# A change to a kernel

A Trainium2 kernel in raw Bass. Each change is traced through the code before it is run; then its result is given, and at the end why.

## The inputs

The reference program's inputs, by name, type and shape:

~~~text
L0_attn_a_hidden_states: float32 [4, 256, 512]
L0_attn_a_w_attn: float32 [512, 1536]
L0_attn_a_b_attn: float32 [1536]
L0_attn_a_w_proj: float32 [512, 512]
L0_attn_a_b_proj: float32 [512]
L0_attn_b_w_gate: float32 [1376, 512]
L0_attn_b_w_up: float32 [1376, 512]
L0_attn_b_w_down: float32 [512, 1376]
L0_ffn_gate_w: float32 [513, 3]
L0_ffn_gate_b: float32 [3]
L0_ffn_w1: float32 [3, 512, 512]
L0_ffn_b1: float32 [3, 512]
L0_ffn_w2: float32 [3, 512, 512]
L0_ffn_b2: float32 [3, 512]
~~~

## The kernel

This version passes the check below. Parts that the changes do not touch are left out, as marked.

~~~python
from contextlib import ExitStack
from typing import NamedTuple
import numpy as np
import concourse.bass as bass
from concourse import mybir
F32 = mybir.dt.float32
F32R = mybir.dt.float32r
BF16 = mybir.dt.bfloat16
U16 = mybir.dt.uint16
I32 = mybir.dt.int32
ALU = mybir.AluOpType
ACT = mybir.ActivationFunctionType
AX = mybir.AxisListType
P = 128
NEG = -1.0e30
EPS = 1e-5
# ... lines 17 to 22 stand in the diff
class Signal:
    def __init__(self, sem, per, base=0):
        self.sem, self.per, self.base = sem, per, base
    def count(self, step, k):
        return (self.base + step) * self.per + k
    def later(self, steps):
        return Signal(self.sem, self.per, self.base + steps)
def need(eng, signal, step, k):
    if signal.count(step, k) > 0:
        eng.wait_ge(signal.sem, signal.count(step, k))
# ... lines 33 to 91 left out
def alibi_slopes(n):
    base = 2 ** (-2 ** (-(np.log2(n) - 3)))
    return (base ** np.arange(1, n + 1, dtype=np.float32)).astype(np.float32)
def bf16_parts(a, n):
    out = []
    for _ in range(n):
        top = (a.astype(np.float32).view(np.uint32) & 0xFFFF0000).view(np.float32)
        out.append((top.view(np.uint32) >> 16).astype(np.uint16))
        a = a - top.astype(np.float64)
    return out
def alibi_rows(H, S):
    ramp = alibi_slopes(H).astype(np.float64)[:, None] * np.arange(S, dtype=np.float64)[None, :]
    one = np.full((H, S), 0x3F80, np.uint16)
    k_rows, q_rows = [], []
    for kp, qp in zip(bf16_parts(ramp, BIAS_PARTS), bf16_parts(-ramp, BIAS_PARTS)):
# ... lines 107 to 112 stand in the diff
    turned = np.arange(D).reshape(2, H // 2, HD).transpose(0, 2, 1).reshape(D)
    return np.concatenate([turned, D + turned, 2 * D + np.arange(D)])
def build(nc, x_in, w_attn, b_attn, w_proj, b_proj, w_gate, w_up, w_down,
          gate_w, gate_b, w1_in, b1_in, w2_in, b2_in, k_alibi, q_alibi, out):
    B, S, D = x_in.shape
    H = k_alibi.shape[1]
    HD = D // H
    KC = D // P
    T = B * S // P
    TB = S // P
# ... lines 123 to 125 left out
    IM = I // D * D
    IT = I - IM
    G = 4
    NG = H // G
    HT = D // P
# ... lines 131 to 136 stand in the diff
    AIM = KEEP - LADDER // 2
    VISION = int(S * 0.3)
    GROUPS = ((0, B - 2), (B - 2, B))
    assert TB == 2 and D == 512 and B >= 4
    with ExitStack() as ctx:
        def sem(name):
            return ctx.enter_context(nc.semaphore(name))
        def sig(name, per):
            return Signal(sem(name), per)
        SIZE = {F32: 4, F32R: 4, I32: 4, BF16: 2, U16: 2}
        at = [32 * ((nc.sbuf_base + 31) // 32)]
        def sb(name, shape, dt, offset=None):
            n = SIZE[dt]
            for s in shape[1:]:
                n *= s
            if offset is None:
                offset = at[0]
                at[0] += 32 * ((n + 31) // 32)
                assert at[0] <= nc.sbuf_usable_end, (name, at[0])
            assert offset + n <= nc.sbuf_usable_end, (name, offset + n)
            return nc.alloc_sbuf_tensor_at(name, shape, dt, offset=offset)
        x_sb = sb("x_sb", [P, T, D], F32)
        ident = sb("ident", [P, P], F32)
        ident16 = sb("ident16", [P, P], BF16)
# ... lines 161 to 182 left out
        b2_at = at[0]
# ... lines 184 to 212 left out
        arena = at[0]
        W = 4 * KC * D * E
        LATE = 2 * W
        FFN_AT = LATE + W
        FFN_SIZE = 41344
        G_AT = FFN_AT + FFN_SIZE
        H_AT = G_AT + W
        assert arena + H_AT + W <= nc.sbuf_usable_end, arena + H_AT + W - nc.sbuf_usable_end
# ... lines 221 to 228 stand in the diff
        wproj_at = at[0]
        wproj_raw = sb("wproj_raw", [P, KC, D], F32)
# ... lines 231 to 253 stand in the diff
        rstd = sb("rstd", [P, TB], F32)
        assert at[0] <= arena + H_AT, (at[0] - arena, H_AT)
        wqkv_hi = sb("wqkv_hi", [P, 3, KC, D], F32R, arena + H_AT)
        oT_hi = sb("oT_hi", [P, TB, KC, P], F32R, arena + H_AT + W)
        bias_v = sb("bias_v", [P, D], F32, b2_at)
# ... lines 259 to 266 left out
        at[0] = arena + FFN_AT
# ... lines 268 to 270 left out
        past_hT = at[0]
# ... lines 272 to 275 left out
        assert at[0] <= arena + G_AT
        at[0] = past_hT
# ... lines 278 to 283 left out
        assert at[0] <= arena + G_AT, at[0] - arena - G_AT
# ... lines 285 to 296 left out
        at[0] = arena + H_AT + MAIN
# ... lines 298 to 300 left out
        at[0] = arena + W + MAIN
# ... lines 302 to 304 left out
        assert at[0] <= arena + 2 * W
        def size_rows(n):
            return (mlp_s_main, mlp_size_main) if n % 2 == 1 else (mlp_s_next, mlp_size_next)
        def turned(n):
            if n % 3 == 2:
                return hT_hi_third[:, :, :], hT_lo_third[:, :, :], hT_all_third[:, :, :]
            return hT_hi[:, n % 3], hT_lo[:, n % 3], hT_all[:, n % 3]
# ... lines 312 to 318 stand in the diff
        bias_out, bias_rows = sem("bias_out"), sem("bias_rows")
        qk_bias_in, bias_v_in = sem("qk_bias_in"), sem("bias_v_in")
        stat = sig("stat", 2 * TB)
        rstd_ok = sig("rstd_ok", 2)
        h_ok = sig("h_ok", TB)
# ... lines 324 to 337 left out
        GHALF = NG // 2
        s_ps = sig("s_ps", NG)
        max_ok = sig("max_ok", 2 * NG)
        nm_cut = sig("nm_cut", 4)
        nmT_ps = sig("nmT_ps", 1)
        nmT_ok = sig("nmT_ok", 1)
# ... lines 344 to 349 stand in the diff
        rden_ok = sig("rden_ok", NG)
        norm_ok = sig("norm_ok", NG)
        oT_ps = sig("oT_ps", TB)
        oT_ok = sig("oT_ok", TB)
        oT_low = sig("oT_low", TB)
        y_ps = sig("y_ps", TB)
        x_add = sig("x_add", TB)
        norm2 = NormSignals(stat=sig("norm_stat", 2), rstd=sig("norm_rstd", 3))
        norm3, norm4 = norm2.later(T), norm2.later(2 * T)
# ... lines 359 to 385 left out
        cuts = nc.dram_tensor("cuts", (2, 2, 3, D // 2, S), BF16, kind="Internal").ap()
# ... lines 387 to 389 left out
        slot = [ps[:, 0:3, :], ps[:, 3:6, :]]
# ... lines 391 to 406 left out
        def send_rows(eng, b, half, side):
            stack = (qst, kst)[side]
            hs = slice(half * H // 2, (half + 1) * H // 2)
            for t, term in enumerate(TERMS):
                eng.dma_start(stack[t:TROWS:len(TERMS), hs, :],
# ... lines 412 to 417 left out
        block = ctx.enter_context(nc.Block())
        @block.sync
        def _(sp):
# ... lines 421 to 425 left out
            sp.dma_start(qk_bias[:, :, :], b_attn[0:2 * D].rearrange("(p s m) -> p s m", s=2, p=P)).then_inc(qk_bias_in, 16)
            load_part(1)
            sp.dma_start(bias_cols[0:D // NBIAS, :], b_proj.rearrange("(p n) -> p n", n=NBIAS)).then_inc(bias_in, 16)
            sp.dma_start(bias_cols[D // NBIAS:P, :], b1_in.rearrange("e (p n) -> (e p) n", n=NBIAS)
                         ).then_inc(bias_in, 16)
# ... lines 431 to 438 stand in the diff
            sp.wait_ge(bias_zero, 2)
            for i in range(3):
                sp.dma_start(bias_proj[32 * i:32 * i + 1, :], bias_cuts[i:i + 1, 0:D]).then_inc(bias_rows, 16)
                sp.dma_start(bias1[32 * i:32 * i + 1, :, :].rearrange("a e n -> a (e n)"),
                             bias_cuts[i:i + 1, D:]).then_inc(bias_rows, 16)
# ... lines 444 to 455 left out
            def send_maxima(b):
                need(sp, nmT_ok, b, 1)
                for m in range(MAX_PARTS):
                    sp.dma_start(qst[SROWS + m:SROWS + m + 1, :, :],
                                 nmaxT[m * H:(m + 1) * H, :]).then_inc(nm_in.sem, 16)
# ... lines 461 to 463 left out
            def load_wide(w_in, main, end, here):
                w = w_in.rearrange("(c p) n -> p c n", p=P)
                sp.dma_start(main[:, :, :], w[:, :, 0:IM]).then_inc(here, 16)
                sp.dma_start(end[:, :, :], w[:, :, IM:I]).then_inc(here, 16)
            write_cuts(0, 0)
# ... lines 469 to 474 stand in the diff
            sp.dma_start(wproj_raw[:, :, :], w_proj.rearrange("(c p) n -> p c n", p=P)).then_inc(wproj_in, 16)
            for b in range(B - 1):
                write_cuts(b + 1, 0)
                send_maxima(b)
                write_cuts(b + 1, 1)
# ... lines 480 to 508 left out
        @block.gpsimd
        def _(pool):
            nc.gpsimd.memset(ident[:, :], 0.0).then_inc(ident_ok, 1)
            nc.gpsimd.memset(neg_half[:, :], -0.5).then_inc(ident_ok, 1)
            pool.wait_ge(ident_ok, 2)
            nc.gpsimd.affine_select(out=ident[:, :], in_=ident[:, :], compare_op=ALU.not_equal, fill=1.0,
                                    base=0, pattern=[[-1, P]], channel_multiplier=1).then_inc(ident_ok, 1)
# ... lines 516 to 522 stand in the diff
                for s in range(3):
                    for e in range(E):
                        nc.gpsimd.memset(rank_of[:, s, e:e + 1], float(s - (2, 1, 0)[e])).then_inc(ranks_set, 1)
# ... lines 526 to 541 stand in the diff
                for i in range(BITS):
                    nc.gpsimd.memset(bits[:, i:i + 1], 1 << (BITS - 1 - i)).then_inc(bits_set, 1)
            def ln(b):
                need(pool, stat, b, 2 * TB)
                nc.gpsimd.tensor_scalar(spread[:, :], moments[:, :, 1], EPS, None, ALU.add).then_inc(rstd_ok.sem, 1)
                need(pool, rstd_ok, b, 1)
                nc.gpsimd.tensor_tensor(rstd[:, :], spread[:, :], neg_half[:, :], ALU.pow).then_inc(rstd_ok.sem, 1)
            def cut(b):
                for k, f in enumerate(turned_order(b)):
                    side, pair = f % 2, f // 2
                    need(pool, part2, b, k + 1)
                    r = resid[:, k % 2, :].rearrange("p (h t) -> p h t", h=2)
# ... lines 554 to 559 stand in the diff
                nc.gpsimd.tensor_scalar(ln_spread[:, :], ln_moments[:, t, 1:2], EPS, None,
                                        ALU.add).then_inc(norm.rstd.sem, 1)
                need(pool, norm.rstd, t, 1)
                nc.gpsimd.tensor_tensor(ln_rstd[:, t:t + 1], ln_spread[:, :], neg_half[:, 0:1],
                                        ALU.pow).then_inc(norm.rstd.sem, 1)
                need(pool, norm.rstd, t, 2)
                nc.gpsimd.tensor_scalar(ln_shift[:, t:t + 1], ln_moments[:, t, 0:1], -1.0, ln_rstd[:, t:t + 1],
                                        ALU.mult, ALU.mult).then_inc(norm.rstd.sem, 1)
            def scale_route(norm, route, k):
# ... lines 569 to 575 left out
                nc.gpsimd.tensor_tensor(logits_n[:, ts, :], logits[:, ts, :],
                                        ln_rstd[:, ts].unsqueeze(2).broadcast_to([P, (last - first) * TB, E]),
# ... lines 578 to 582 left out
                    last = nc.gpsimd.tensor_tensor(low[:, e, c], raw[:, e, c], high[:, e, c].bitcast(F32),
                                                   ALU.subtract)
                last.then_inc(w_low.sem, 1)
            ln(0)
            need(pool, h_ok, 0, TB)
# ... lines 588 to 602 stand in the diff
                need(pool, mlp.hT, n, 2)
                high, low, whole = turned(n)
                nc.gpsimd.tensor_tensor(low, whole, high.bitcast(F32), ALU.subtract).then_inc(mlp.hT_low.sem, 1)
            for n in range(T - 2):
                norm_rstd(norm3, n)
            mlp_low(0)
            norm_rstd(norm3, T - 2)
            mlp_low(1)
            mlp_low(2)
            norm_rstd(norm3, T - 1)
            for n in range(T):
                if n >= 1:
                    norm_rstd(norm4, n - 1)
# ... lines 616 to 621 left out
            norm_rstd(norm4, T - 1)
            scale_route(norm4, route2, 1)
        @block.scalar
        def _(act):
# ... lines 626 to 638 left out
            def maxima(b):
                need(act, nmT_ps, b, 1)
                nc.scalar.copy(nmaxT[0:MAX_PARTS * H, :],
                               maxima_bank[0:MAX_PARTS * H, 0:S]).then_inc(nmT_ok.sem, 1)
            def first_part(b, f):
# ... lines 644 to 648 left out
                for i in range(2):
                    last = nc.scalar.activation(parts[:, side, pair, 0, i, :], turn_bank(b, f)[:, i * S:(i + 1) * S],
                                                ACT.Identity, bias=qk_bias[:, side, 2 * pair + i:2 * pair + i + 1])
# ... lines 652 to 663 left out
                nc.scalar.mul(gate_mean[:, :], gate_sum[:, :], -1.0 / D).then_inc(gate_ok, 1)
                act.wait_ge(gate_ok, E + 1)
                for e in range(E):
                    nc.scalar.activation(gate_v[:, 0:D, e], gate_v[:, 0:D, e], ACT.Identity,
                                         bias=gate_mean[:, e:e + 1]).then_inc(gate_ok, 1)
# ... lines 669 to 677 stand in the diff
                    if b >= 1 and g == 5:
                        magnitudes(norm2, route1, (b - 1) * TB)
                if b == B - 1:
                    for n in range(2):
                        normal_row(norm2, n, ffn1.row)
                    ffn_turned(ffn1, 0, FIRST_HT_BANK)
                if b >= 1:
                    magnitudes(norm2, route1, (b - 1) * TB + 1)
# ... lines 686 to 720 left out
            nc.scalar.mul(qk_bias[:, 0, :], qk_bias[:, 0, :], SCALE).then_inc(qk_bias_scaled, 1)
# ... lines 722 to 735 left out
            for b in range(B - 1):
                if b == 1:
                    act.wait_ge(wproj_in, 16)
# ... lines 739 to 766 left out
            def ffn_act(ffn, norm, route, weights, ending):
                for n in range(1, T + 2):
# ... lines 769 to 779 left out
                    if n == 1:
                        weights()
# ... lines 782 to 812 left out
            normal_row(norm2, 2, ffn1.row)
            need(act, y_ps, B - 1, TB)
            second_weights(w2_first, 0, (0, 1))
            ffn_act(ffn1, norm2, route1, lambda: second_weights(w2_first, 0, (2,)), to_mlp)
# ... lines 817 to 868 left out
        @block.vector
        def _(dve):
# ... lines 871 to 876 left out
            def ln_rows(b):
                need(dve, rstd_ok, b, 2)
                need(dve, hT_ps, b - 1, TB)
                for j in range(TB):
                    nc.vector.tensor_scalar(h_sb[:, j, :], x_sb[:, b * TB + j, :], moments[:, j, 0:1],
                                            rstd[:, j:j + 1], ALU.subtract, ALU.mult).then_inc(h_ok.sem, 1)
            def turned_rows_low(b, j):
                need(dve, hT_ok, b, j + 1)
                at_j = slice(j * P, (j + 1) * P)
                nc.vector.tensor_tensor(rowsT_lo[:, :, at_j], row_banks(b)[j].rearrange("p (c t) -> p c t", c=KC),
# ... lines 887 to 906 left out
            def residue(b, f):
# ... lines 908 to 912 left out
                for i in range(2):
                    last = nc.vector.scalar_tensor_tensor(
                        out=resid[:, k % 2, i * S:(i + 1) * S], in0=turn_bank(b, f)[:, i * S:(i + 1) * S],
                        scalar=qk_bias[:, side, 2 * pair + i:2 * pair + i + 1], in1=parts[:, side, pair, 0, i, :],
                        op0=ALU.add, op1=ALU.subtract)
                last.then_inc(res1.sem, 1)
            def maxima(b, between):
                for g in range(NG):
                    need(dve, s_ps, b, g + 1)
                    sl = slot[g % 2]
                    nc.vector.tensor_reduce(nmax[:, 0, g * G:(g + 1) * G],
                                            sl[:, 0, :].rearrange("p (h k) -> p h k", h=G),
                                            AX.X, ALU.max, negate=True).then_inc(max_ok.sem, 1)
                    nc.vector.tensor_reduce(nmax[:, 1, g * G:(g + 1) * G],
                                            sl[:, 1:3, :].rearrange("p s (h k) -> p (s h) k", h=2),
                                            AX.X, ALU.max, negate=True).then_inc(max_ok.sem, 1)
                    between(g)
                need(dve, max_ok, b, 2 * NG)
# ... lines 931 to 939 left out
            def attend(b):
                def normalise(g):
                    need(dve, oTr_ps, b, g + 1)
                    o = work[g % 2][:, S:2 * S].rearrange("p (j h e) -> p j h e", j=TB, h=G)
# ... lines 944 to 947 left out
                    nc.vector.tensor_tensor(
                        o_tok[:, :, g * G * HD:(g + 1) * G * HD].rearrange("p j (h d) -> p j h d", h=G),
                        o[:, :, :, 0:HD], scale.broadcast_to([P, TB, G, HD]), ALU.mult).then_inc(norm_ok.sem, 1)
                for g in range(NG):
                    need(dve, pv_ps, b, g + 1)
                    nc.vector.tensor_copy(outT[:, g % 2, :], work[g % 2][:, 0:S]).then_inc(outT_ok.sem, 1)
                    if g >= 1:
                        normalise(g - 1)
                    if b >= 1 and g < 2:
                        norm_stats(norm2, (b - 1) * TB + g)
                    if b == B - 1:
                        if g == 2:
                            router.scores()
# ... lines 961 to 964 left out
                        elif g == 5:
                            router.weights()
# ... lines 967 to 980 left out
                normalise(NG - 1)
# ... lines 982 to 1003 left out
            def cut_biases():
                dve.wait_ge(bias_in, 32)
# ... lines 1006 to 1040 left out
            def early(g):
# ... lines 1042 to 1064 left out
            for b in range(B - 1):
                maxima(b, early if b == 0 else lambda g: steady(b, g))
# ... lines 1067 to 1073 left out
            class Router:
# ... lines 1075 to 1094 left out
                def scores(self):
                    nb, nt, row, link, post = self.nb, self.nt, self.row, self.link, self.post
                    tt, ts = nc.vector.tensor_tensor, nc.vector.tensor_scalar
                    need(dve, self.group.taken, 0, 1)
                    vis, text_ = row(1, nb), row(1, 2 * nb)[:, nb:2 * nb]
                    ahead = row(1, (2 + E) * nb)[:, 2 * nb:].rearrange("p (b e) -> p b e", b=nb)
                    link(ts(row(2, nb), vis, 1.0 / (VISION * D), 1e-8, ALU.mult, ALU.add))
                    link(nc.vector.reciprocal(row(3, nb), row(2, nb)))
                    link(nc.vector.scalar_tensor_tensor(out=row(4, nb), in0=text_, scalar=1.0 / ((S - VISION) * D),
                                                        in1=row(3, nb), op0=ALU.mult, op1=ALU.mult))
                    rg = row(5, nb * E).rearrange("p (b e) -> p b e", b=nb)
                    link(tt(rg, row(4, nb).unsqueeze(2).broadcast_to([P, nb, E]),
                            gate_v[:, D:D + 1, :].broadcast_to([P, nb, E]), ALU.mult))
                    link(tt(rg, rg, gate_bias[:, :].unsqueeze(1).broadcast_to([P, nb, E]), ALU.add))
                    self.token = row(6, nb * E).rearrange("p (b e) -> p b e", b=nb)
                    post(tt(self.token, ahead, rg, ALU.add))
                    need(dve, self.group.scaled, 0, 2)
                    link(tt(self.tiles(7), logits_n[:, self.t0:self.t1, :].rearrange("p (b j) e -> p b j e", b=nb),
                            rg.unsqueeze(2).broadcast_to([P, nb, TB, E]), ALU.add))
                    lg = row(7, nt * E).rearrange("p (t e) -> p t e", t=nt)
                    link(nc.vector.tensor_reduce(row(8, nt), lg, AX.X, ALU.max))
                    tt(row(0, nt * E).rearrange("p (t e) -> p t e", t=nt), lg,
                       row(8, nt).unsqueeze(2).broadcast_to([P, nt, E]),
                       ALU.subtract).then_inc(self.group.shifted.sem, 1)
                def ranks(self):
# ... lines 1120 to 1124 left out
                    post(tt(first_beats, token[:, :, 0:1].broadcast_to([P, nb, 2]), token[:, :, 1:3], ALU.is_ge))
                    link(tt(second_beats, token[:, :, 1], token[:, :, 2], ALU.is_ge))
# ... lines 1127 to 1132 left out
                    link(tt(self.has, rank.unsqueeze(1).broadcast_to([P, 3, nb, E]),
                            rank_of[:, :, :].unsqueeze(2).broadcast_to([P, 3, nb, E]), ALU.is_equal))
# ... lines 1135 to 1137 left out
                def weights(self):
# ... lines 1139 to 1153 left out
                    link(tt(top, top, inverse.unsqueeze(1).broadcast_to([P, 2, nt]), ALU.mult))
                    shares = [coef[:, t0:t1, :].rearrange("p (b j) e -> p b j e", b=nb), self.tiles(16)]
                    for s in range(2):
                        for j in range(TB):
                            (post if j < TB - 1 else link)(
                                tt(shares[s][:, :, j, :], top[:, s, j::TB].unsqueeze(2).broadcast_to([P, nb, E]),
                                   self.has[:, s, :, :], ALU.mult))
                def middle_weights(self):
# ... lines 1162 to 1165 left out
                    for s, out_expert in ((0, 0), (1, 2)):
                        post(tt(coef_mid[:, s, t0:t1].rearrange("p (b j) -> p b j", b=nb), shares[0][:, :, :, 1],
                                self.has[:, 2, :, out_expert].unsqueeze(2).broadcast_to([P, nb, TB]), ALU.mult))
# ... lines 1169 to 1250 left out
            def ffn_dve(ffn, route, after, weights, ending):
                router = Router(route, 1, HT_BANK, 0)
                for n in range(1, T + 2):
# ... lines 1254 to 1263 left out
                    if n == 1:
                        weights()
# ... lines 1266 to 1273 left out
                    if n == 3:
                        router.scores()
                        router.ranks()
                    elif n == 4:
                        router.weights()
# ... lines 1279 to 1289 left out
            for j in range(TB):
                x_plus(B - 1, j)
                need(dve, x_add, B - 1, j + 1)
                norm_stats(norm2, (B - 1) * TB + j)
# ... lines 1294 to 1296 left out
            def search(n):
# ... lines 1298 to 1314 left out
                link(nc.vector.tensor_scalar(mlp_flag[:, :], size[:, :], threshold[:, :], None, ALU.is_ge, ALU.add,
# ... lines 1316 to 1337 left out
            def search_bits(n):
# ... lines 1339 to 1341 left out
                with dve.Fori(0, BITS) as bit:
# ... lines 1343 to 1348 left out
                    nc.vector.tensor_scalar(mlp_flag[:, :], size[:, :], cut_try[:, :].bitcast(F32), None,
                                            ALU.is_ge, ALU.add, accum_out=cut_count[:, :]).then_inc(mlp.slow.sem, 1)
                    after(2)
                    nc.vector.scalar_tensor_tensor(out=cut_add[:, :], in0=cut_count[:, :], scalar=float(KEEP),
                                                   in1=bits[:, bass.ds(bit, 1)], op0=ALU.is_ge,
# ... lines 1354 to 1365 left out
                link(nc.vector.tensor_scalar(mlp_flag[:, :], size[:, :], cut, None,
                                             ALU.is_ge, ALU.add, accum_out=cut_count[:, :]))
# ... lines 1368 to 1373 left out
                link(nc.vector.scalar_tensor_tensor(out=mlp_flag[:, :], in0=size[:, :], scalar=cut,
                                                    in1=mlp_flag[:, :], op0=ALU.is_ge, op1=ALU.subtract))
# ... lines 1376 to 1404 left out
            for n in range(T):
# ... lines 1406 to 1421 left out
                if n == T - 3:
                    router.scores()
                    router.ranks()
                elif n == T - 2:
                    router.weights()
# ... lines 1427 to 1431 left out
        @block.tensor
        def _(pe):
            def turn_rows(b):
                need(pe, h_ok, b, TB)
                for j in range(TB):
# ... lines 1437 to 1440 left out
                    for c in range(KC):
                        m = nc.tensor.transpose(row_banks(b)[j][:, c * P:(c + 1) * P],
                                                h_sb[:, j, c * P:(c + 1) * P], ident[:, :])
                    m.then_inc(hT_ps.sem, 1)
            projections = [(hT_ok, wqkv_high, rowsT_hi, wqkv_hi), (hT_ok, wqkv_low, rowsT_hi, wqkv_lo),
                           (hT_low, wqkv_high, rowsT_lo, wqkv_hi)]
            def value(b, j):
                if b >= 1 and j == 0:
                    need(pe, norm_ok, b - 1, NG - 1)
# ... lines 1450 to 1460 left out
            def turned_part(b, f):
# ... lines 1462 to 1466 left out
                for m in range(2):
                    columns = slice((2 * pair + m) * P, (2 * pair + m + 1) * P)
                    for i, (rows_there, weight_there, rows, weight) in enumerate(projections):
# ... lines 1470 to 1472 left out
                        for c in range(KC):
                            last = nc.tensor.matmul(turn_bank(b, f)[:, m * S:(m + 1) * S], weight[:, side, c, columns],
# ... lines 1475 to 1491 left out
            def diagonal(mask, n):
                return mask[:, :].unsqueeze(1).broadcast_to([P, n, P])
            def scores(b, g):
                if g % GHALF == 0:
                    need(pe, scat[g // GHALF], b, scat[g // GHALF].per)
                sl = slot[g % 2]
                if g >= 2:
                    need(pe, max_ok, b, 2 * (g - 1))
                nc.tensor.matmul(sl[:, 0, :].rearrange("p (h k) -> p h k", h=G), ident16[:, :], diagonal(maskS, G),
                                 start=True, stop=False, skip_group_check=True)
                for s in range(2):
                    nc.tensor.matmul(sl[:, 1 + s, :].rearrange("p (h k) -> p h k", h=2)[:, :, P:S], ident16[:, :],
                                     diagonal(maskS, 2), start=True, stop=False, skip_group_check=True)
                for i in range(G):
                    h = g * G + i
                    nc.tensor.matmul(sl[:, 0, i * P:(i + 1) * P], qst[0:SROWS, h, 0:P],
                                     kst[0:SROWS, h, 0:P], start=False, stop=True, skip_group_check=True)
                    m = nc.tensor.matmul(sl[:, 1 + i // 2, (i % 2) * S:(i % 2 + 1) * S],
                                         qst[0:SROWS, h, P:S], kst[0:SROWS, h, :],
                                         start=False, stop=True, skip_group_check=True)
                m.then_inc(s_ps.sem, 1)
            def maxima(b):
                need(pe, nm_cut, b, 4)
                for j in range(TB):
                    m = nc.tensor.transpose(maxima_bank[0:MAX_PARTS * H, j * P:(j + 1) * P],
                                            nmax_p[:, j, :, :].rearrange("p m h -> p (m h)"), ident16[:, :])
                m.then_inc(nmT_ps.sem, 1)
            def scores_t(b, g):
                sl = slot[g % 2]
                if g == 0:
                    need(pe, nmT_ok, b, 1)
                elif g == 1:
# ... lines 1524 to 1554 stand in the diff
                need(pe, outT_ok, b, g + 1)
                for j in range(TB):
                    m = nc.tensor.transpose(work[g % 2][:, S + j * P:S + (j + 1) * P],
                                            outT[:, g % 2, j * P:(j + 1) * P], ident[:, :])
                m.then_inc(oTr_ps.sem, 1)
            def route_sums(route, k, bank, column):
# ... lines 1561 to 1566 left out
                nc.tensor.matmul(part[:, 0:nb], vision[:, :], first, start=True, stop=True, skip_group_check=True)
                nc.tensor.matmul(part[:, nb:2 * nb], text[:, :], first, start=True, stop=False,
                                 skip_group_check=True)
                nc.tensor.matmul(part[:, nb:2 * nb], ones32[:, :], second, start=False, stop=True,
                                 skip_group_check=True)
                nc.tensor.matmul(part[:, 2 * nb:], first_row[:, :], logits_n[:, first_b * TB:last_b * TB:2, :],
                                 start=True, stop=True, skip_group_check=True
# ... lines 1574 to 1633 left out
            def ffn_pe(ffn, route, w1, w2, use, bank_free, ending):
                for n in range(1, T + 2):
# ... lines 1636 to 1645 left out
                    if n >= 2:
                        ffn_back(ffn, w2, use, n - 2)
                    if n < T:
                        ffn_front(ffn, route, w1, use, n)
                    if n == 2:
# ... lines 1651 to 1664 stand in the diff
                            need(pe, res1, 1, n + 3)
# ... lines 1666 to 1675 stand in the diff
            turn_rows(0)
            for f in turned_order(0):
                turned_part(0, f)
            for j in range(TB):
                value(0, j)
# ... lines 1681 to 1687 stand in the diff
            scores(0, 2)
            turned_part(1, 2)
            scores(0, 3)
            scores(0, 4)
            turned_part(1, 3)
            for g in (5, 6, 7):
                scores(0, g)
# ... lines 1695 to 1697 left out
            for b in range(1, B - 1):
                value(b, 0)
                scores(b, 1)
                pe.wait_ge(norm_ok.sem, norm_ok.count(b - 1, NG))
                turn_heads(b - 1, 0, work[1])
                scores(b, 2)
# ... lines 1704 to 1706 left out
                scores(b, 3)
                turn_rows(b + 1)
                scores(b, 4)
                scores(b, 5)
                turned_part(b + 1, 0)
                scores(b, 6)
                turned_part(b + 1, 1)
                scores(b, 7)
# ... lines 1715 to 1722 left out
            scores(B - 1, 1)
            pe.wait_ge(norm_ok.sem, norm_ok.count(B - 2, NG))
            turn_heads(B - 2, 0, work[1])
            scores(B - 1, 2)
# ... lines 1727 to 1729 left out
            scores(B - 1, 3)
            scores(B - 1, 4)
            pe.wait_ge(v_out.sem, v_out.count(B - 1, TB))
            route_sums(route1, 0, 7, 0)
            for g in (5, 6, 7):
                scores(B - 1, g)
# ... lines 1736 to 1741 left out
            need(pe, norm_ok, B - 1, NG)
# ... lines 1743 to 1777 left out
            def check(n):
# ... lines 1779 to 1782 left out
                nc.tensor.matmul(check_ps, failed[:, :], ones32[:, 0:1], start=True, stop=True,
                                 skip_group_check=True).then_inc(mlp.check.sem, 1)
# ... lines 1785 to 1845 left out
_INS = ["L0_attn_a_hidden_states", "L0_attn_a_w_attn", "L0_attn_a_b_attn", "L0_attn_a_w_proj", "L0_attn_a_b_proj",
# ... lines 1847 to 1849 left out
def kernel(**inputs):
# ... lines 1851 to 1853 left out
    arrays = {f"in_{name}": np.ascontiguousarray(inputs[name].T if name in _TURNED else inputs[name])
              for name in _INS}
    B, S, D = arrays["in_" + _INS[0]].shape
    H = 32
    arrays["k_alibi"], arrays["q_alibi"] = alibi_rows(H, S)
    for name in ("L0_attn_a_w_attn", "L0_attn_a_b_attn"):
        arrays["in_" + name] = np.ascontiguousarray(arrays["in_" + name][..., attention_columns(H, D)])
    bias = arrays["in_L0_attn_a_b_attn"]
    arrays["in_L0_attn_a_b_attn"] = np.concatenate([bias[:2 * D].reshape(-1, P).T.reshape(-1), bias[2 * D:]])
    args = [nc.dram_tensor(n, a.shape, mybir.dt.from_np(a.dtype), kind="ExternalInput").ap()
            for n, a in arrays.items()]
    out = nc.dram_tensor("out", (B, S, D), F32, kind="ExternalOutput").ap()
# ... lines 1866 to 1868 left out
~~~

## The check

Each version is built for the chip and then run in the instruction-level simulator with its race detector on. The run must end, and the outputs must be finite and agree with the reference within bounds. A version can fail by a data race, a semaphore race, a deadlock, NaN or inf, wrong values, a read of memory that it has not written, or a refusal by the build. The simulator fills memory that was never written with NaN and refuses most reads of bytes that still belong to an earlier tile.

## Change 1, to the kernel above

~~~diff
--- before.py
+++ after.py
@@ -17,6 +17,7 @@
 TERMS = [(0, 0), (0, 1), (0, 2), (1, 0), (1, 1), (2, 0)]
 BIAS_PARTS = 4
 MAX_PARTS = 3
+BLOCK = 16
 FIRST_GUESS = 0.78
 STEPS = (0.0011, 0.0011, 0.0010, 0.0008, 0.0006)
 LADDER = 8
@@ -107,6 +108,11 @@
         k_rows += [kp, one]
         q_rows += [one, qp]
     k_rows += [one] * MAX_PARTS
+    q_rows += [0 * one] * MAX_PARTS
+    block = np.arange(S) // BLOCK
+    for i in range(S // BLOCK - 1):
+        k_rows.append(np.broadcast_to(bf16_parts(np.where(block > i, NEG, 0.0), 1)[0], (H, S)))
+        q_rows.append(np.broadcast_to(bf16_parts(np.where(block == i, 1.0, 0.0), 1)[0], (H, S)))
     return np.stack(k_rows), np.stack(q_rows)
 def attention_columns(H, D):
     HD = D // H
@@ -131,6 +137,7 @@
     TROWS = len(TERMS) * HD
     SROWS = TROWS + 2 * BIAS_PARTS
     MROWS = SROWS + MAX_PARTS
+    AROWS = MROWS + S // BLOCK - 1
     SCALE = 1.0 / HD
     KEEP = I - I // 2
     BITS = 31
@@ -221,8 +228,8 @@
         wqkv_at = at[0]
         wqkv_raw = sb("wqkv_raw", [P, 3, KC, D], F32)
         wqkv_lo = sb("wqkv_lo", [P, 3, KC, D], F32R, wqkv_at)
-        qk_bias = sb("qk_bias", [P, 2, HT], F32)
-        at[0] = wqkv_at + 3 * 4 * KC * D + 4 * TB * 2 * D
+        h_sb = sb("h_sb", [P, TB, D], F32)
+        rowsT_lo = sb("rowsT_lo", [P, KC, S], F32R)
         parts = sb("parts", [P, 2, 2, 3, HT // 2, S], BF16)
         resid = sb("resid", [P, 2, 2 * S], F32)
         assert at[0] == arena + LATE
@@ -231,23 +238,21 @@
         wproj_lo = sb("wproj_lo", [P, KC, D], F32R, wproj_at)
         wproj_hi = sb("wproj_hi", [P, KC, D], F32R)
         rowsT_hi = sb("rowsT_hi", [P, KC, S], F32R)
-        rowsT_lo = sb("rowsT_lo", [P, KC, S], F32R)
         qst = sb("qst", [P, H, S], BF16)
         kst = sb("kst", [P, H, S], BF16)
         v_ones = sb("v_ones", [P, TB, H, 2 * HD], F32)
-        probsT = sb("probsT", [P, 2, 3 * D], F32)
+        probsT = sb("probsT", [P, 3, 3 * D], F32)
         outT = sb("outT", [P, 2, S], F32)
         o_at = at[0]
         o_tok = sb("o_tok", [P, TB, D], F32)
         oT_lo = sb("oT_lo", [P, TB, KC, P], F32R, o_at)
         rden = sb("rden", [P, 2, TB * G], F32)
         maskS = sb("maskS", [P, P], BF16)
-        maskT = sb("maskT", [P, P], BF16)
+        qk_bias = sb("qk_bias", [P, 2, HT], F32)
         nmax = sb("nmax", [P, TB, H], F32)
         nmax_r = sb("nmax_r", [P, TB, H], F32)
         nmax_p = sb("nmax_p", [P, TB, MAX_PARTS, H], BF16)
         nmaxT = sb("nmaxT", [P, S], BF16)
-        h_sb = sb("h_sb", [P, TB, D], F32)
         stats = sb("stats", [P, TB, 6], F32)
         moments = sb("moments", [P, TB, 2], F32)
         spread = sb("spread", [P, TB], F32)
@@ -312,7 +317,7 @@
         ps = ctx.enter_context(nc.psum_tensor("ps", [P, 8, 512], F32))
         x_first, x_next, x_rest = sem("x_first"), sem("x_next"), sem("x_rest")
         wqkv_in = [sem(f"wqkv_in{n}") for n in range(3)]
-        wproj_in, alibi_in, bias_in = sem("wproj_in"), sem("alibi_in"), sem("bias_in")
+        wproj_in, alibi_in, blocks_in, bias_in = sem("wproj_in"), sem("alibi_in"), sem("blocks_in"), sem("bias_in")
         consts, ident_ok, bits_set = sem("consts"), sem("ident_ok"), sem("bits_set")
         ranks_set, gate_ok = sem("ranks_set"), sem("gate_ok")
         bias_cut, bias_zero, qk_bias_scaled = sem("bias_cut"), sem("bias_zero"), sem("qk_bias_scaled")
@@ -344,6 +349,7 @@
         nm_in = sig("nm_in", 16 * MAX_PARTS)
         sT_ps = sig("sT_ps", NG)
         exp_ok = sig("exp_ok", NG)
+        causal = sig("causal", 2 * NG)
         pv_ps = sig("pv_ps", NG)
         outT_ok = sig("outT_ok", NG)
         oTr_ps = sig("oTr_ps", NG)
@@ -431,8 +437,8 @@
             sp.dma_start(x_sb[:, TB:2 * TB, :], x_v[:, TB:2 * TB, :]).then_inc(x_next, 16)
             load_part(2)
             sp.dma_start(bias_v[:, :], b_attn[2 * D:3 * D].partition_broadcast(P)).then_inc(bias_v_in, 16)
-            sp.dma_start(kst[TROWS:MROWS, :, :].bitcast(U16), k_alibi).then_inc(alibi_in, 16)
-            sp.dma_start(qst[TROWS:SROWS, :, :].bitcast(U16), q_alibi).then_inc(alibi_in, 16)
+            sp.dma_start(kst[TROWS:MROWS, :, :].bitcast(U16), k_alibi[0:MROWS - TROWS]).then_inc(alibi_in, 16)
+            sp.dma_start(qst[TROWS:SROWS, :, :].bitcast(U16), q_alibi[0:SROWS - TROWS]).then_inc(alibi_in, 16)
             sp.wait_ge(bias_cut, 4)
             sp.dma_start(bias_cuts.rearrange("i (p n) -> p i n", p=P), bias_parts[:, :, :]).then_inc(bias_out, 16)
             sp.wait_ge(bias_out, 16)
@@ -469,6 +475,8 @@
             write_cuts(0, 1)
             gather(0, 0, (0,))
             gather(0, 1, (0,))
+            sp.dma_start(kst[MROWS:AROWS, :, :].bitcast(U16), k_alibi[MROWS - TROWS:]).then_inc(blocks_in, 16)
+            sp.dma_start(qst[MROWS:AROWS, :, :].bitcast(U16), q_alibi[MROWS - TROWS:]).then_inc(blocks_in, 16)
             sp.dma_start(x_sb[:, 2 * TB:T, :], x_v[:, 2 * TB:T, :]).then_inc(x_rest, 16)
             sp.dma_start(gate_row[:, :], gate_w.rearrange("d e -> (d e)").partition_broadcast(P)).then_inc(gate_in, 16)
             sp.dma_start(gate_bias[:, :], gate_b.partition_broadcast(P)).then_inc(gate_in, 16)
@@ -516,7 +524,6 @@
             nc.gpsimd.memset(ones16[:, :], 1.0).then_inc(ident_ok, 1)
             def constants():
                 nc.gpsimd.memset(maskS[:, :], 0.0).then_inc(consts, 1)
-                nc.gpsimd.memset(maskT[:, :], 0.0).then_inc(consts, 1)
                 nc.gpsimd.memset(vision[:, :], 1.0).then_inc(consts, 1)
                 nc.gpsimd.memset(ones32[:, :], 1.0).then_inc(consts, 1)
                 nc.gpsimd.memset(first_row[:, :], 1.0).then_inc(consts, 1)
@@ -526,16 +533,14 @@
                 nc.gpsimd.memset(v_ones[:, :, :, HD:2 * HD], 1.0).then_inc(consts, 1)
                 pool.wait_ge(ident_ok, 3)
                 nc.gpsimd.tensor_copy(ident16[:, :], ident[:, :]).then_inc(consts, 1)
-                pool.wait_ge(consts, 5)
+                pool.wait_ge(consts, 4)
                 nc.gpsimd.affine_select(out=maskS[:, :], in_=maskS[:, :], compare_op=ALU.is_ge, fill=NEG,
                                         base=0, pattern=[[-1, P]], channel_multiplier=1).then_inc(consts, 1)
-                nc.gpsimd.affine_select(out=maskT[:, :], in_=maskT[:, :], compare_op=ALU.is_ge, fill=NEG,
-                                        base=0, pattern=[[1, P]], channel_multiplier=-1).then_inc(consts, 1)
                 nc.gpsimd.affine_select(out=vision[:, :], in_=vision[:, :], compare_op=ALU.is_ge, fill=0.0,
                                         base=VISION - 1, pattern=[[0, P]], channel_multiplier=-1).then_inc(consts, 1)
                 nc.gpsimd.affine_select(out=first_row[:, :], in_=first_row[:, :], compare_op=ALU.is_ge, fill=0.0,
                                         base=0, pattern=[[0, P]], channel_multiplier=-1).then_inc(consts, 1)
-                pool.wait_ge(consts, 10)
+                pool.wait_ge(consts, 8)
                 nc.gpsimd.tensor_tensor(text[:, :], ones32[:, :], vision[:, :], ALU.subtract).then_inc(consts, 1)
                 for i in range(1 + LADDER):
                     nc.gpsimd.memset(numbers[:, i:i + 1], float(i)).then_inc(bits_set, 1)
@@ -554,6 +559,16 @@
                     nc.gpsimd.tensor_tensor(parts[:, side, pair, 2, :, :], r,
                                             parts[:, side, pair, 1, :, :], ALU.subtract
                                             ).then_inc(part3.sem, 1)
+            def blank(b, between):
+                for g in range(NG):
+                    need(pool, exp_ok, b, g + 1)
+                    late = probsT[:, g % 3, 0:D].rearrange("p (h t) -> p h t", h=G)
+                    early = probsT[:, g % 3, D:].rearrange("p (h t) -> p h t", h=G)[:, :, 0:P]
+                    for weights in (early, late):
+                        nc.gpsimd.affine_select(out=weights, in_=weights, compare_op=ALU.is_ge, fill=0.0, base=0,
+                                                pattern=[[0, G], [1, P]], channel_multiplier=-1
+                                                ).then_inc(causal.sem, 1)
+                    between(g)
             def norm_rstd(norm, t):
                 need(pool, norm.stat, t, 2)
                 need(pool, norm.rstd, t - 1, 3)
@@ -588,15 +603,17 @@
             constants()
             ln(1)
             cut(0)
+            def small(b, g):
+                if b >= 1 and g in (3, 4):
+                    norm_rstd(norm2, (b - 1) * TB + g - 3)
+                if b + 2 < B and g == 6:
+                    ln(b + 2)
             for b in range(B - 1):
                 cut(b + 1)
-                if b >= 1:
-                    for j in range(TB):
-                        norm_rstd(norm2, (b - 1) * TB + j)
-                if b + 2 < B:
-                    ln(b + 2)
+                blank(b, lambda g: small(b, g))
             scale_route(norm2, route1, 0)
-            for t in range((B - 2) * TB, T):
+            blank(B - 1, lambda g: small(B - 1, g))
+            for t in range((B - 1) * TB, T):
                 norm_rstd(norm2, t)
             scale_route(norm2, route1, 1)
             def mlp_low(n):
@@ -669,9 +686,9 @@
             def attend(b):
                 for g in range(NG):
                     need(act, sT_ps, b, g + 1)
-                    if g >= 2:
-                        need(act, pv_ps, b, g - 1)
-                    nc.scalar.activation(probsT[:, g % 2, :].rearrange("p (k n) -> p k n", k=3), slot[g % 2],
+                    if g >= 3:
+                        need(act, pv_ps, b, g - 2)
+                    nc.scalar.activation(probsT[:, g % 3, :].rearrange("p (k n) -> p k n", k=3), slot[g % 2],
                                          ACT.Exp).then_inc(exp_ok.sem, 1)
                     if b == B - 1 and g == 3:
                         route_exp(route1.groups[0], *GROUPS[0])
@@ -1524,31 +1541,26 @@
                     need(pe, max_ok, b, 2 * NG)
                 else:
                     need(pe, exp_ok, b, g - 1)
-                nc.tensor.matmul(sl[:, 0, :].rearrange("p (h k) -> p h k", h=G), ident16[:, :], diagonal(maskT, G),
-                                 start=True, stop=False, skip_group_check=True)
-                for s in range(2):
-                    nc.tensor.matmul(sl[:, 1 + s, :].rearrange("p (h k) -> p h k", h=2)[:, :, 0:P], ident16[:, :],
-                                     diagonal(maskT, 2), start=True, stop=False, skip_group_check=True)
                 for i in range(G):
                     h = g * G + i
-                    nc.tensor.matmul(sl[:, 0, i * P:(i + 1) * P], kst[0:MROWS, h, P:S],
-                                     qst[0:MROWS, h, P:S], start=False, stop=True, skip_group_check=True)
+                    nc.tensor.matmul(sl[:, 0, i * P:(i + 1) * P], kst[0:AROWS, h, P:S],
+                                     qst[0:AROWS, h, P:S], start=True, stop=True, skip_group_check=True)
                     m = nc.tensor.matmul(sl[:, 1 + i // 2, (i % 2) * S:(i % 2 + 1) * S],
-                                         kst[0:MROWS, h, 0:P], qst[0:MROWS, h, :],
-                                         start=False, stop=True, skip_group_check=True)
+                                         kst[0:AROWS, h, 0:P], qst[0:AROWS, h, :],
+                                         start=True, stop=True, skip_group_check=True)
                 m.then_inc(sT_ps.sem, 1)
             def weigh(b, g):
-                need(pe, exp_ok, b, g + 1)
+                need(pe, causal, b, 2 * (g + 1))
                 o_ps = work[g % 2]
                 for i in range(G):
                     h = g * G + i
                     nc.tensor.matmul(o_ps[32 * i:32 * i + 2 * HD, 0:S], v_ones[:, 0, h, :],
-                                     probsT[:, g % 2, D + i * S:D + (i + 1) * S],
+                                     probsT[:, g % 3, D + i * S:D + (i + 1) * S],
                                      start=True, stop=False, tile_position=(0, 32 * i), skip_group_check=True)
                 for i in range(G):
                     h = g * G + i
                     m = nc.tensor.matmul(o_ps[32 * i:32 * i + 2 * HD, P:S], v_ones[:, 1, h, :],
-                                         probsT[:, g % 2, i * P:(i + 1) * P],
+                                         probsT[:, g % 3, i * P:(i + 1) * P],
                                          start=False, stop=True, tile_position=(0, 32 * i), skip_group_check=True)
                 m.then_inc(pv_ps.sem, 1)
             def back(b, g):
@@ -1651,14 +1663,18 @@
                         route_sums(route, 1, HT_BANK, 0)
             def attend(b):
                 need(pe, nm_in, b, nm_in.per)
+                if b == 0:
+                    pe.wait_ge(blocks_in, 32)
                 need(pe, v_out, b, TB)
-                for g in range(NG + 2):
+                for g in range(NG + 3):
                     if g < NG:
                         scores_t(b, g)
                     if g == 0 and 1 <= b < B - 1:
                         project_heads(b - 1, 1)
-                    if 1 <= g <= NG:
-                        n = g - 1
+                    if g == NG + 1 and b < B - 1:
+                        scores(b + 1, 0)
+                    if 2 <= g <= NG + 1:
+                        n = g - 2
                         if n >= 2:
                             need(pe, norm_ok, b, n - 1)
                         elif b == 0:
@@ -1666,10 +1682,8 @@
                         else:
                             need(pe, x_add, b - 1, n + 1)
                         weigh(b, n)
-                    if g == NG + 1 and b < B - 1:
-                        scores(b + 1, 0)
-                    if g >= 2:
-                        back(b, g - 2)
+                    if g >= 3:
+                        back(b, g - 3)
                     if g == NG and b == B - 1:
                         ffn_turn(ffn1, 0, FIRST_HT_BANK)
             pe.wait_ge(ident_ok, 4)
@@ -1681,7 +1695,7 @@
             turn_rows(1)
             turned_part(1, 0)
             pe.wait_ge(alibi_in, 32)
-            pe.wait_ge(consts, 11)
+            pe.wait_ge(consts, 9)
             scores(0, 0)
             turned_part(1, 1)
             scores(0, 1)
~~~

### Trace

1. The hunks in order.
 - `BLOCK = 16`. `alibi_rows` adds 3 zero rows for q and 15 block rows for k and q.
 - `AROWS = MROWS + S // BLOCK - 1`.
 - SBUF: `h_sb` and `rowsT_lo` move behind `wqkv_raw`, `qk_bias` moves to the late region, `probsT` gets 3 buffers, `maskT` goes.
 - New semaphores `blocks_in` and `causal`.
 - SP: sliced alibi loads and two block loads.
 - Pool: fewer `consts` increments, new `blank`, moved `norm_rstd` and `ln`.
 - ACT: exp writes `g % 3` and waits three back.
 - PE: mask matmuls leave `scores_t`, `weigh` waits `causal`, `attend` runs `NG + 3` steps, the consts wait becomes 9.

2. Row shapes. S=256, H=32, HD=16, so TROWS=96, SROWS=104, MROWS=107, AROWS=107+16-1=122, within 128 partitions. `k_rows` is 8+3+15=26, `q_rows` 8+3+15=26. `k_alibi[0:11]` fills kst 96..106, `q_alibi[0:8]` fills qst 96..103, and `[11:]` gives 15 rows for 107..121. `send_maxima` fills qst 104..106. Every row of `[0:AROWS]` has a writer.

3. Are rows 107..121 written before the first read? PE does `pe.wait_ge(blocks_in, 32)` at b=0, and exactly two DMAs of 16 feed it. `gather` writes only `stack[t:TROWS:...]`, so the rows survive each batch. `scores` reads only `0:SROWS`, so the late load touches none of its partitions.

4. Does the mask still come out causal? Row i adds NEG where key block > i and query block == i. For query block 15 nothing lies later. Across blocks exp gives 0. Inside a block future keys get a finite exp: the slope is below 1 over at most 15 positions, so no overflow is apparent. `blank` then keeps t - p >= 0. `late` is keys 128..255 by queries 128..255, and `early` is `D:` viewed 4 x 256, cut to queries 0..127. These are the two triangles; keys 0..127 by queries 128..255 are all allowed. `v_ones` also carries the denominator, and it is summed after blanking.

5. PSUM flags. The mask matmuls that carried `start=True` are gone. Each product now has `start=True, stop=True`. In bank 0 four 128-column outputs, in banks 1 and 2 two 256-column outputs each. The Trainium skill's PSUM page says `first_mm` clears bits over the bank and not data; nothing accumulates afterwards, so the earlier columns stay. All 512 columns are written before exp reads them.

6. Consts. Increments now: maskS, vision, ones32, first_row = 4, `v_ones` 5, ident16 6. `wait 4` covers the memsets. Selects give 7, 8, 9; `wait 8` covers vision before `text`; PE's 9 covers maskS, ident16 and first_row. Formerly 5, 7, 11 with waits 5, 10, 11: the same cut points. Whether another wait on `consts` stands in left-out lines is not visible.

7. `probsT` reuse. ACT at g=3 waits `pv_ps` count 1, so weigh(0) is done with buffer 0; g=7 waits 6-1+0: `g - 2` = 5, so weigh(4) is done, buffer 1. That corrects any notion of six; 7 % 3 = 4 % 3 = 1, right. At the next batch g=0 waits `sT_ps`, raised by a matmul issued after weigh(b-1,7); matmuls complete in order. Pool blanks after `exp_ok` g+1, PE reads after `causal` 2(g+1), so ACT's part is ordered through Pool.

8. PE schedule. g=2: scores_t(2), weigh(0). g=5: scores_t(5), weigh(3), back(2). g=9: scores(b+1,0), weigh(7), back(6). g=10: back(7). Does scores(b+1,0) overwrite slot 0 before exp(6) read it? weigh(6) at g=8 waited `causal` 14, and Pool reached that after `exp_ok` 7. Ordered. scores(b+1,1) follows weigh(7), hence exp(7). weigh n still precedes back n-1, and norm_ok n-1 still guards `work`.

9. Pool cycles. `cut(b+1)` now precedes `blank(b)`. For b=0 all four turned_parts are issued before attend(0). For later b, parts 0 and 1 stand before `scores(b, 7)`; the place of 2 and 3 is left out.
 `norm_rstd` at g=3, 4 needs DVE's stats of g=0, 1, which need weigh(0), weigh(1) and back(0) only: blanks 0 and 1. ACT's magnitudes at g=5 need DVE's stats of g=0. No cycle.
 `scale_route(norm2, route1, 0)` stands before blank(B-1); `route_sums` reads its `logits_n` before attend(B-1), so its inputs are earlier.
 `ln(b+2)` at g=6 waits `stat(b+2)`. Stats at DVE step g<=6 suffice, since `pv_ps` 7 needs only blank 6. Their line is left out.

10. Last batch. ACT's route_exp at g=3 waits DVE's g=2, which needs weigh(2) and back(1) at PE g=4, and those need exp 2 and blank 2. Free. `ffn_turn` at g=8 now comes before weigh(7); it needs rows that ACT makes after exp(7), and exp(7) needs weigh(4). No cycle.

11. Space. `wqkv_raw` 24576 + `h_sb` 4096 + `rowsT_lo` 4096 + `parts` 12288 + `resid` 4096 = 49152 = 2W, so the assert holds. Late region from LATE: wproj 16384, rowsT_hi 4096, qst 16384, kst 16384, v_ones 8192, probsT 18432, outT 2048, o_tok 4096, small tensors 1920. In all 87936, against W+41344+24576=90496. It fits with 2560 to spare.

12. Do moved bytes meet later overlays? qst now covers FFN_AT-4096..+12288, kst ..28672, v_ones ..36864. ACT writes the first FFN rows after exp(7), when qst and kst are dead, but v_ones lives until weigh(7), and it starts 4096 bytes lower than before. The row offsets are left out. `rowsT_lo` and `h_sb` now lie in [W, 2W), formerly padding; `rowsT_lo` lives until `value(B-1)`. The waits of the FFN loads there are left out too. No printed line shows a clash.

13. Weighing. The printed counts, rows, triangles and orders all close. The riskiest new access is `weigh` reading `probsT` after three engines touched it, closed by `need(pe, causal, b, 2 * (g + 1))`. The remaining doubt is overlays (a race) and `stat` timing (a hang) in unseen lines. The forecast is that the version will pass.

Verdict before the run: it passes the check (chance of passing: 74 in 100).

### Result

The version passed the check. It also gave the right result on a Trainium2 chip.

## Why change 1 passed

A near version produced NaN or inf:

~~~text
NonfiniteError: dt.float32@ps_set:[[4096, 128], [1, 1536]]_acted has 512 nonfinite elements, 0.26041666666666663%
~~~

From that version to this one (the hunks that bear on the fault; 3 others are left out):

~~~diff
--- before.py
+++ after.py
@@ -18,4 +18,5 @@
 BIAS_PARTS = 4
 MAX_PARTS = 3
+BLOCK = 16
 FIRST_GUESS = 0.78
 STEPS = (0.0011, 0.0011, 0.0010, 0.0008, 0.0006)
@@ -108,4 +109,9 @@
         q_rows += [one, qp]
     k_rows += [one] * MAX_PARTS
+    q_rows += [0 * one] * MAX_PARTS
+    block = np.arange(S) // BLOCK
+    for i in range(S // BLOCK - 1):
+        k_rows.append(np.broadcast_to(bf16_parts(np.where(block > i, NEG, 0.0), 1)[0], (H, S)))
+        q_rows.append(np.broadcast_to(bf16_parts(np.where(block == i, 1.0, 0.0), 1)[0], (H, S)))
     return np.stack(k_rows), np.stack(q_rows)
 def attention_columns(H, D):
@@ -132,4 +138,5 @@
     SROWS = TROWS + 2 * BIAS_PARTS
     MROWS = SROWS + MAX_PARTS
+    AROWS = MROWS + S // BLOCK - 1
     SCALE = 1.0 / HD
     KEEP = I - I // 2
@@ -469,4 +476,6 @@
             gather(0, 0, (0,))
             gather(0, 1, (0,))
+            sp.dma_start(kst[MROWS:AROWS, :, :].bitcast(U16), k_alibi[MROWS - TROWS:]).then_inc(blocks_in, 16)
+            sp.dma_start(qst[MROWS:AROWS, :, :].bitcast(U16), q_alibi[MROWS - TROWS:]).then_inc(blocks_in, 16)
             sp.dma_start(x_sb[:, 2 * TB:T, :], x_v[:, 2 * TB:T, :]).then_inc(x_rest, 16)
             sp.dma_start(gate_row[:, :], gate_w.rearrange("d e -> (d e)").partition_broadcast(P)).then_inc(gate_in, 16)
@@ -1535,8 +1544,8 @@
                 for i in range(G):
                     h = g * G + i
-                    nc.tensor.matmul(sl[:, 0, i * P:(i + 1) * P], kst[0:MROWS, h, P:S],
-                                     qst[0:MROWS, h, P:S], start=True, stop=True, skip_group_check=True)
+                    nc.tensor.matmul(sl[:, 0, i * P:(i + 1) * P], kst[0:AROWS, h, P:S],
+                                     qst[0:AROWS, h, P:S], start=True, stop=True, skip_group_check=True)
                     m = nc.tensor.matmul(sl[:, 1 + i // 2, (i % 2) * S:(i % 2 + 1) * S],
-                                         kst[0:MROWS, h, 0:P], qst[0:MROWS, h, :],
+                                         kst[0:AROWS, h, 0:P], qst[0:AROWS, h, :],
                                          start=True, stop=True, skip_group_check=True)
                 m.then_inc(sT_ps.sem, 1)
~~~

The weak point is the exponential of keys that no longer meet a mask. The maxima come from `scores`, which keeps `maskS`, so only keys up to the query bound them. `scores_t` lost its `maskT` matmuls, and `blank` zeroes the future keys only after `ACT.Exp`. A key d places ahead gains about slope × d over the row's maximum.

`alibi_slopes(32)` gives 2^-0.25 = 0.841, then 0.707. Inside one 128 × 128 triangle d reaches 127, so head 0 reaches about 106.8, while fp32 exp overflows near 88.7.

The near version reads `kst[0:MROWS...]`, without block rows. Its message names an activation output of 1536 columns, likely the Exp over a three-bank slot. Its count fits the bias alone: head 0 overflows for d from 106 to 127, 253 places in each of two triangles; head 1 for d of 126 and 127, 3 places in each. That makes 506 + 6 = 512.

Here `np.where(block > i, NEG, 0.0)` against `np.where(block == i, 1.0, 0.0)`, read through `kst[0:AROWS, ...]`, drives later blocks to zero. Only d up to 15 remains, about 12.6, and `blank` clears it. The rule comes from the code and the message: the Exp result must itself be finite, even where a later select overwrites it. The near version on a chip: not run.

The trace in hindsight. The forecast was right. Step 4 decided it: "The slope is below 1 over at most 15 positions", which recounts to 0.841 × 15 = 12.6. It did not work out that without the rows the gap is 127 and overflows.

Step 12 is false in "formerly padding": the first 32 bytes at W held `qk_bias`, and the other 8160 were padding.

The sums of step 11 recount: 49152, 87936, 90496, 2560. The doubts of steps 9 and 12, the place of parts 2 and 3, the `stat` line and the overlays, rested on left-out lines; the pass settles them for the simulator, and the chip run gave the right result.

To carry over. When a mask before an exponential is replaced by a select after it, compute the largest unmasked exponent from the bias slope and the longest remaining gap, since the exponential itself must stay finite.
